# A change to a kernel

A Trainium2 kernel in Tile for eight cores. Each change is traced through the code before it is run; then its result is given, and at the end why.

## The reference

~~~python
import numpy as np
import jax
import jax.numpy as jnp
def _softmax(x, axis=-1):
    return jax.nn.softmax(x, axis=axis)
def _gelu(x):
    return jax.nn.gelu(x, approximate=True)
def _silu(x):
    return jax.nn.silu(x)
def _sigmoid(x):
    return jax.nn.sigmoid(x)
def _layernorm(x, axis=-1, eps=1e-05):
    m = jnp.mean(x, axis=axis, keepdims=True)
    v = jnp.var(x, axis=axis, keepdims=True)
    return (x - m) / jnp.sqrt(v + eps)
def _scatter_add(tgt, idx, src, axis=0):
    return tgt.at[idx].add(src)
def _segment_sum(src, seg, n):
    return jax.ops.segment_sum(src, seg, n)
kernel_name = 'mk_prb_d1_jaxref_r8_dca872'
def setup_float32(seed: int=0):
    np.random.seed(seed)
    _w = jnp.asarray
    def _L0_attn_setup():
        import jax, jax.numpy as jnp
        import numpy as np
        EMB = 128
        HEADS = 16
        HEAD_SIZE = EMB // HEADS
        B, T = (2, 256)
        key = jax.random.key(0)
        k1, k2, k3 = jax.random.split(key, 3)
        x = jax.random.normal(k1, (B, T, EMB), dtype=jnp.float32)
        w_qkv = jax.random.normal(k2, (EMB, 3 * EMB), dtype=jnp.float32) * EMB ** (-0.5)
        w_proj = jax.random.normal(k3, (EMB, EMB), dtype=jnp.float32) * EMB ** (-0.5)
        b_proj = jnp.zeros((EMB,), dtype=jnp.float32)
        return {'x': x, 'w_qkv': w_qkv, 'w_proj': w_proj, 'b_proj': b_proj}
    _L0_attn_in = _L0_attn_setup()
    def _L0_ffn_setup():
        import jax, jax.numpy as jnp
        import numpy as np
        HIDDEN = 128
        INTER = 512
        N_EXPERTS = 8
        TOP_K = 2
        INIT_STD = 0.02
        key = jax.random.key(0)
        ks = jax.random.split(key, 6)
        x = jax.random.normal(ks[0], (2, 128, HIDDEN), dtype=jnp.float32)
        Wg = jax.random.normal(ks[1], (N_EXPERTS, HIDDEN), dtype=jnp.float32) * INIT_STD
        W1 = jax.random.normal(ks[2], (N_EXPERTS, HIDDEN, INTER), dtype=jnp.float32) * INIT_STD
        b1 = jnp.zeros((N_EXPERTS, INTER), dtype=jnp.float32)
        W2 = jax.random.normal(ks[3], (N_EXPERTS, INTER, HIDDEN), dtype=jnp.float32) * INIT_STD
        b2 = jnp.zeros((N_EXPERTS, HIDDEN), dtype=jnp.float32)
        return {'x': x, 'Wg': Wg, 'W1': W1, 'b1': b1, 'W2': W2, 'b2': b2}
    _L0_ffn_in = _L0_ffn_setup()
    _d = {'L0_attn_x': _L0_attn_in['x'], 'L0_attn_w_qkv': _L0_attn_in['w_qkv'], 'L0_attn_w_proj': _L0_attn_in['w_proj'], 'L0_attn_b_proj': _L0_attn_in['b_proj'], 'L0_ffn_Wg': _L0_ffn_in['Wg'], 'L0_ffn_W1': _L0_ffn_in['W1'], 'L0_ffn_b1': _L0_ffn_in['b1'], 'L0_ffn_W2': _L0_ffn_in['W2'], 'L0_ffn_b2': _L0_ffn_in['b2']}
    _x0 = _d['L0_attn_x']
    _d['L0_attn_x'] = jax.random.normal(jax.random.fold_in(jax.random.key(0), 1), (4, 1024, 128), dtype=_x0.dtype)
    del _x0
    return _d
def reference_float32(L0_attn_x, L0_attn_w_qkv, L0_attn_w_proj, L0_attn_b_proj, L0_ffn_Wg, L0_ffn_W1, L0_ffn_b1, L0_ffn_W2, L0_ffn_b2):
    def _L0_attn_ref(x, w_qkv, w_proj, b_proj):
        import jax, jax.numpy as jnp
        import numpy as np
        EMB = 128
        HEADS = 16
        HEAD_SIZE = EMB // HEADS
        B, T = (2, 256)
        Bb, Tt, C = x.shape
        qkv = x @ w_qkv
        q, k, v = jnp.split(qkv, 3, axis=-1)
        q = q.reshape(Bb, Tt, HEADS, HEAD_SIZE).transpose(0, 2, 1, 3)
        k = k.reshape(Bb, Tt, HEADS, HEAD_SIZE).transpose(0, 2, 1, 3)
        v = v.reshape(Bb, Tt, HEADS, HEAD_SIZE).transpose(0, 2, 1, 3)
        scale = HEAD_SIZE ** (-0.5)
        wei = jnp.einsum('bhqd,bhkd->bhqk', q, k) * scale
        causal = jnp.tril(jnp.ones((Tt, Tt), dtype=bool))
        wei = jnp.where(causal, wei, -jnp.inf)
        wei = jax.nn.softmax(wei, axis=-1)
        out = jnp.einsum('bhqk,bhkd->bhqd', wei, v)
        out = out.transpose(0, 2, 1, 3).reshape(Bb, Tt, C)
        out = out @ w_proj + b_proj
        return out
    def _L0_ffn_ref(x, Wg, W1, b1, W2, b2):
        import jax, jax.numpy as jnp
        import numpy as np
        HIDDEN = 128
        INTER = 512
        N_EXPERTS = 8
        TOP_K = 2
        INIT_STD = 0.02
        orig_shape = x.shape
        xt = x.reshape(-1, HIDDEN)
        T = xt.shape[0]
        logits = xt @ Wg.T
        topk_logits, topk_idx = jax.lax.top_k(logits, TOP_K)
        w = jax.nn.softmax(topk_logits, axis=-1)
        rows = jnp.arange(T)[:, None]
        gates = jnp.zeros((T, N_EXPERTS), xt.dtype).at[rows, topk_idx].add(w)
        h = jnp.einsum('th,ehi->tei', xt, W1) + b1
        h = jax.nn.gelu(h, approximate=False)
        o = jnp.einsum('tei,eih->teh', h, W2) + b2
        y = jnp.einsum('te,teh->th', gates, o)
        return y.reshape(orig_shape)
    x = L0_attn_x
    xn = _layernorm(x, axis=-1)
    x = x + _L0_attn_ref(xn, L0_attn_w_qkv, L0_attn_w_proj, L0_attn_b_proj) + _L0_ffn_ref(xn, L0_ffn_Wg, L0_ffn_W1, L0_ffn_b1, L0_ffn_W2, L0_ffn_b2)
    return x
_drawn_inputs = setup_float32
def setup_float32(seed=0):
    import zlib
    import numpy as np
    out = dict(_drawn_inputs(seed))
    spreads = {'L0_attn_b_proj': (0.0, 0.1), 'L0_ffn_b1': (0.0, 0.483), 'L0_ffn_b2': (0.0, 0.1)}
    factors = {}
    for name, (base, spread) in spreads.items():
        noise = np.random.default_rng([zlib.crc32(name.encode()), seed]).standard_normal(out[name].shape)
        drawn = base * np.exp(spread * noise) if base else spread * noise
        out[name] = jnp.asarray(drawn.astype(out[name].dtype))
    for name, factor in factors.items():
        out[name] = (out[name] * factor).astype(out[name].dtype)
    return out
def setup_inputs():
    return {k: jnp.asarray(v).astype(jnp.bfloat16) for k, v in setup_float32(0).items()}
def reference(**inputs):
    out = reference_float32(**{k: v.astype(jnp.float32) for k, v in inputs.items()})
    return jax.tree.map(lambda v: v.astype(jnp.bfloat16), out)
~~~

## The kernel

This version passes the check below. Parts that the changes do not touch are left out, as marked.

~~~python
import contextlib
import concourse.bass as bass
import concourse.tile as tile
from concourse import mybir
from concourse.masks import make_identity
BF = mybir.dt.bfloat16
F32 = mybir.dt.float32
I32 = mybir.dt.int32
ACTF = mybir.ActivationFunctionType
ALU = mybir.AluOpType
ET = mybir.EngineType
AX = mybir.AxisListType
PSUM = bass.MemoryType.PSUM
SCALE = 8 ** -0.5
BOUND = 70.0
CAP = 192
def input_shard_spec():
    return {"L0_attn_x": (("core_a", "core_b"), None, None)}
def kernel(tc, ins, outs):
    nc = tc.nc
    x = ins["L0_attn_x"]
    wqkv, wproj, bproj = ins["L0_attn_w_qkv"], ins["L0_attn_w_proj"], ins["L0_attn_b_proj"]
    Wg, W1, b1, W2, b2 = (ins["L0_ffn_" + k] for k in ("Wg", "W1", "b1", "W2", "b2"))
    out = outs[0]
    with contextlib.ExitStack() as st:
        cst = st.enter_context(tc.tile_pool(name="cst", bufs=1))
        pp = st.enter_context(tc.tile_pool(name="pp", bufs=4))
        sm = st.enter_context(tc.tile_pool(name="sm", bufs=2))
        psS = st.enter_context(tc.tile_pool(name="psS", bufs=2, space=PSUM))
        psA = st.enter_context(tc.tile_pool(name="psA", bufs=1, space=PSUM))
        def misc(shape, dt, name):
            return psA.tile(shape, dt, name=name, tag="misc")
        xin = cst.tile([128, 8, 128], BF, name="xin")
# ... lines 34 to 36 left out
        wq = cst.tile([128, 384], BF, name="wq")
        nc.sync.dma_start(out=wq[:], in_=wqkv[:, :])
        nc.scalar.dma_start(out=xin[:, 4:8, :], in_=xv[1])
        wg = cst.tile([8, 128], BF, name="wg")
        nc.sync.dma_start(out=wg[:], in_=Wg[:, :])
        wp = cst.tile([128, 128], BF, name="wp")
# ... lines 43 to 45 left out
        b2p = cst.tile([9, 128], BF, name="b2p")
        nc.sync.dma_start(out=b2p[0:8, :], in_=b2[:, :])
        nc.sync.dma_start(out=b2p[8:9, :], in_=bproj[:].unsqueeze(0))
        par_sp = nc.sync.partition_id() % 2
        xo = cst.tile([128, 4, 128], BF, name="xo")
        xov = x[0].rearrange("(c p two) d -> two p c d", p=128, two=2)
        nc.sync.dma_start(out=xo[:], in_=xov[bass.ds(par_sp, 1), :, :, :].squeeze(0))
        b1s = cst.tile([8, 512], BF, name="b1s")
        nc.sync.dma_start(out=b1s[:], in_=b1[:, :])
        w1 = cst.tile([128, 8, 512], BF, name="w1")
        w2 = cst.tile([128, 8, 4, 128], BF, name="w2")
        for g in range(2):
            nc.sync.dma_start(out=w1[:, 4 * g:4 * g + 4, :], in_=W1[4 * g:4 * g + 4].rearrange("e h i -> h e i"))
            nc.sync.dma_start(out=w2[:, 4 * g:4 * g + 4], in_=W2[4 * g:4 * g + 4].rearrange("e (p k) h -> p e k h", k=4))
        b1t = cst.tile([128, 8, 4], BF, name="b1t")
        nc.sync.dma_start(out=b1t[:], in_=b1.rearrange("e (p k) -> p e k", k=4), allow_slow_non_contiguous=True)
        regs = {}
        warm = cst.tile([128, 512], BF, name="warm")
        epst = cst.tile([128, 1], F32, name="epst")
        dmy = cst.tile([128, 1], F32, name="dmy")
        iot = cst.tile([128, 258], F32, name="iot")
        nc.gpsimd.iota(iot[:], pattern=[[1, 258]], base=0, channel_multiplier=-1, allow_small_or_imprecise_dtypes=True)
        ident = cst.tile([128, 128], BF, name="ident")
        msk = cst.tile([128, 64], BF, name="msk")
        ut = cst.tile([128, 128], BF, name="ut")
        def first():
            nc.vector.memset(warm[:], 0.0)
            wps = psA.tile([128, 512], F32, name="wps", tag="acc")
            for k in range(11):
                nc.tensor.matmul(wps[:], lhsT=warm[:, 0:128], rhs=warm[:], start=True, stop=True)
            nc.vector.memset(epst[:], 1e-5)
            nc.vector.memset(dmy[:], 0.0)
            regs["v"] = nc.vector.partition_id() % 2
            regs["t"] = nc.tensor.partition_id() % 2
            nc.vector.tensor_scalar(out=ident[:], in0=iot[:, 0:128], scalar1=0.0, scalar2=None, op0=ALU.is_equal)
            nc.vector.tensor_scalar(out=msk[:], in0=iot[:, 0:130].rearrange("p (q two) -> p two q", two=2)[:, bass.ds(regs["v"], 1), 0:64].squeeze(1),
                                    scalar1=0.0, scalar2=None, op0=ALU.is_ge)
        cm = cst.tile([128, 4, 4, 4, 8], BF, name="cm")
        nc.gpsimd.memset(cm[:].bitcast(F32), 0.0)
        for j in range(4):
            nc.gpsimd.memset(cm[:, j, :, j, :], 1.0)
        vz = cst.tile([128, 8, 8, 4, 16], BF, name="vz")
        def vz_fill(g):
            nc.gpsimd.memset(vz[:, 4 * g:4 * g + 4].bitcast(F32), 0.0)
            for kb in range(4 * g, 4 * g + 4):
                nc.gpsimd.memset(vz[:, kb, :, 1:3, 8:16], 1.0)
        wv = cst.tile([128, 8, 2, 8], BF, name="wv")
# ... lines 93 to 95 left out
        ioe = cst.tile([128, 8], F32, name="ioe")
        nc.gpsimd.iota(ioe[:], pattern=[[1, 8]], base=0, channel_multiplier=0, allow_small_or_imprecise_dtypes=True)
        iop = cst.tile([128, 1], F32, name="iop")
        nc.gpsimd.iota(iop[:], pattern=[[1, 1]], base=0, channel_multiplier=1, allow_small_or_imprecise_dtypes=True)
        blk = cst.tile([128, 16], BF, name="blk")
# ... lines 101 to 104 left out
        ios = cst.tile([128, CAP, 8], BF, name="ios")
        nc.gpsimd.iota(ios[:], pattern=[[1, CAP], [0, 8]], base=0, channel_multiplier=0, allow_small_or_imprecise_dtypes=True)
        ones = cst.tile([128, 128], BF, name="ones")
        nc.gpsimd.memset(ones[:], 1.0)
        iop2 = cst.tile([128, 1], F32, name="iop2")
        nc.gpsimd.iota(iop2[0:64, :], pattern=[[1, 1]], base=128, channel_multiplier=1, allow_small_or_imprecise_dtypes=True)
        nc.gpsimd.iota(iop2[64:128, :], pattern=[[1, 1]], base=128, channel_multiplier=1, allow_small_or_imprecise_dtypes=True)
        ohe = cst.tile([8, 8, CAP], BF, name="ohe")
        nc.gpsimd.memset(ohe[:], 1.0)
        nc.gpsimd.affine_select(out=ohe[:], in_=ohe[:], pattern=[[1, 8], [0, CAP]], compare_op=ALU.is_equal, fill=0.0, base=0, channel_multiplier=-1)
        wz = cst.tile([128, 4, 128], BF, name="wz")
        def make_wz():
            nc.vector.tensor_tensor(out=wz[:], in0=cm[:].rearrange("p j a b d -> p j (a b d)"),
                                    in1=wq[:, 0:128].unsqueeze(1).broadcast_to([128, 4, 128]), op=ALU.mult)
        stt = cst.tile([128, 8, 6], F32, name="stt")
        mv = cst.tile([128, 8, 2], F32, name="mv")
        rs = cst.tile([128, 8], F32, name="rs")
        nb = cst.tile([128, 8], F32, name="nb")
        xn = cst.tile([128, 8, 128], BF, name="xn")
        xnT = cst.tile([128, 2, 512], BF, name="xnT")
        kT = cst.tile([128, 1024], BF, name="kT")
        qz = cst.tile([128, 4, 512], BF, name="qz")
        MAGIC = float(0x5f3759df - 0x400000)
        def ln_stats(*js):
            for j in js:
                nc.vector.bn_stats(out=stt[:, j, :], in_=xin[:, j, :])
            for j in js:
                nc.vector.bn_aggr(out=mv[:, j, :], in_=stt[:, j, :])
        def ln_norm_first():
            sd = sm.tile([128, 4], F32, name="sd")
# ... lines 135 to 143 left out
        w4 = cst.tile([128, 4], F32, name="w4")
        si = cst.tile([128, 4], I32, name="si")
        y0 = cst.tile([128, 4], F32, name="y0")
        ya = cst.tile([128, 4], F32, name="ya")
        t4 = cst.tile([128, 4], F32, name="t4")
        def ln_seed():
            nc.vector.tensor_scalar(out=w4[:], in0=mv[:, 4:8, 1], scalar1=1e-5, scalar2=0.5, op0=ALU.add, op1=ALU.mult)
            nc.vector.tensor_scalar(out=si[:], in0=w4[:].bitcast(I32), scalar1=1, scalar2=None, op0=ALU.logical_shift_right)
            nc.vector.tensor_scalar(out=y0[:].bitcast(I32), in0=si[:], scalar1=-1.0, scalar2=MAGIC, op0=ALU.mult, op1=ALU.add)
        def ln_newton(it):
            y, o = (y0[:], ya[:]) if it == 0 else (ya[:], rs[:, 4:8])
            nc.vector.tensor_tensor(out=t4[:], in0=y, in1=y, op=ALU.mult)
            nc.vector.tensor_tensor(out=t4[:], in0=t4[:], in1=w4[:], op=ALU.mult)
            nc.vector.scalar_tensor_tensor(out=o, in0=t4[:], scalar=1.5, in1=y, op0=ALU.subtract, op1=ALU.mult)
        def ln_norm():
            for j in range(4, 8):
                nc.vector.tensor_scalar(out=xn[:, j, :], in0=xin[:, j, :], scalar1=mv[:, j, 0:1], scalar2=rs[:, j:j + 1],
                                        op0=ALU.subtract, op1=ALU.mult)
        def xn_transpose(g):
            tp = misc([128, 512], BF, "tp")
            for j in range(4):
                nc.tensor.transpose(tp[:, 128 * j:128 * j + 128], xn[:, 4 * g + j, :], ident[:])
            return tp
        def xn_evac(g, tp):
            nc.vector.tensor_copy(out=xnT[:, g], in_=tp[:])
        def all_cols(g):
            return xnT[:, g]
        def own_cols(g, par):
            return xnT[:, g].rearrange("c (n two) -> c two n", two=2)[:, bass.ds(par, 1)].squeeze(1)
        def qk(g):
            o = 512 * g
            pk = psS.tile([128, 3, 512], F32, name="pk", tag="S")
            nc.tensor.matmul(pk[:, 0, :], lhsT=wq[:, 128:256], rhs=all_cols(g), start=True, stop=True)
            for j in range(4):
                nc.tensor.matmul(pk[:, 1 + j // 2, 256 * (j % 2):256 * (j % 2) + 256], lhsT=wz[:, j, :], rhs=own_cols(g, regs["t"]), start=True, stop=True)
            return pk
        def qk_evac(g, pk):
            o = 512 * g
            nc.vector.tensor_copy(out=kT[:, o:o + 512], in_=pk[:, 0, :])
            for u in range(2):
                nc.scalar.copy(out=qz[:, 2 * u:2 * u + 2, 256 * g:256 * g + 256], in_=pk[:, 1 + u, :].rearrange("p (j n) -> p j n", j=2))
        def qk_late(g):
            o = 512 * g
            pk = misc([128, 512], F32, "pkl")
            nc.tensor.matmul(pk[:], lhsT=wq[:, 128:256], rhs=all_cols(g), start=True, stop=True)
            nc.vector.tensor_copy(out=kT[:, o:o + 512], in_=pk[:])
            for u in range(2):
                pk = misc([128, 2, 256], F32, "pkq")
                for j in range(2):
                    nc.tensor.matmul(pk[:, j, :], lhsT=wz[:, 2 * u + j, :], rhs=own_cols(g, regs["t"]), start=True, stop=True)
                nc.vector.tensor_copy(out=qz[:, 2 * u:2 * u + 2, 256 * g:256 * g + 256], in_=pk[:])
        def vv(g):
            o = 512 * g
            pv = misc([128, 4, 128], F32, "pv")
            for k in range(4):
                nc.tensor.matmul(pv[:, k, :], lhsT=all_cols(g)[:, 128 * k:128 * k + 128], rhs=wv[:].rearrange("c a s d -> c (a s d)"), start=True, stop=True)
            nc.vector.tensor_copy(out=vz[:, 4 * g:4 * g + 4, :, 1:3, 0:8].rearrange("p k a s d -> p (k a) s d"),
                                  in_=pv[:].rearrange("p k (a s d) -> p (k a) s d", s=2, d=8))
        xq = cst.tile([128, 512], BF, name="xq")
        gt = cst.tile([128, 4, 9], F32, name="gt")
        gT = cst.tile([9, 512], BF, name="gT")
        pm = cst.tile([128, 4, 8], BF, name="pm")
        sel = cst.tile([128, 4, 8], BF, name="sel")
        gb = cst.tile([128, 4, 9], BF, name="gb")
        cnt = cst.tile([1, 1], F32, name="cnt")
        D = [cst.tile([128, CAP, 8], BF, name="D%d" % c) for c in range(4)]
        xno = cst.tile([128, 4, 128], BF, name="xno")
        xg = cst.tile([128, 8, CAP], BF, name="xg")
        gs = cst.tile([128, 12], F32, name="gs")
        pT = cst.tile([8, 512], BF, name="pT")
        pb = cst.tile([128, 8, 512], BF, name="pb")
        pr = cst.tile([128, 4, 512], BF, name="pr")
        GT = cst.tile([128, 12, 512], BF, name="GT")
        osb = cst.tile([128, 12, 128], BF, name="osb")
        pdr = nc.dram_tensor("pos_rows", [8, 512], BF)
        unsafe = cst.tile([1, 1], I32, name="unsafe")
        def gating():
            for g in range(2):
                nc.vector.tensor_copy(out=xq[:, 256 * g:256 * g + 256], in_=own_cols(g, regs["v"]))
            wgT = cst.tile([128, 8], BF, name="wgT")
            tg = misc([128, 8], BF, "tg")
            nc.tensor.transpose(tg[:], wg[:], ident[0:8, 0:8])
            nc.vector.tensor_copy(out=wgT[:], in_=tg[:])
            pg = misc([128, 4, 8], F32, "pg")
            for c in range(4):
                nc.tensor.matmul(pg[:, c, :], lhsT=xq[:, 128 * c:128 * (c + 1)], rhs=wgT[:], start=True, stop=True)
            lg = cst.tile([128, 4, 8], F32, name="lg")
            nc.vector.tensor_copy(out=lg[:], in_=pg[:])
            mx = cst.tile([128, 4, 8], F32, name="mx")
            mi = cst.tile([128, 4, 8], mybir.dt.uint32, name="mi")
            for c in range(4):
                nc.vector.max(out=mx[:, c, :], in_=lg[:, c, :])
                nc.vector.max_index(out=mi[:, c, :], in_max=mx[:, c, :], in_values=lg[:, c, :])
            mif = cst.tile([128, 4, 2], F32, name="mif")
            nc.vector.tensor_copy(out=mif[:], in_=mi[:, :, 0:2])
            dl = cst.tile([128, 4], F32, name="dl")
            nc.vector.tensor_tensor(out=dl[:], in0=mx[:, :, 1], in1=mx[:, :, 0], op=ALU.subtract)
            ed = cst.tile([128, 4], F32, name="ed")
            nc.scalar.activation(out=ed[:], in_=dl[:], func=ACTF.Exp)
            wt = cst.tile([128, 4, 2], F32, name="wt")
            e1 = cst.tile([128, 4], F32, name="e1")
            nc.vector.tensor_scalar(out=e1[:], in0=ed[:], scalar1=1.0, scalar2=None, op0=ALU.add)
            nc.vector.reciprocal(out=wt[:, :, 0], in_=e1[:])
            nc.vector.tensor_tensor(out=wt[:, :, 1], in0=wt[:, :, 0], in1=ed[:], op=ALU.mult)
            nc.gpsimd.memset(gt[:], 1.0)
            oh = cst.tile([128, 2, 4, 8], F32, name="oh")
            og = cst.tile([128, 2, 4, 8], F32, name="og")
            for k in range(2):
                nc.vector.tensor_tensor(out=oh[:, k], in0=ioe[:].unsqueeze(1).broadcast_to([128, 4, 8]),
                                        in1=mif[:, :, k].unsqueeze(2).broadcast_to([128, 4, 8]), op=ALU.is_equal)
                nc.vector.tensor_tensor(out=og[:, k], in0=oh[:, k], in1=wt[:, :, k].unsqueeze(2).broadcast_to([128, 4, 8]), op=ALU.mult)
            nc.vector.tensor_tensor(out=gt[:, :, 0:8], in0=og[:, 0], in1=og[:, 1], op=ALU.add)
            nc.vector.tensor_copy(out=gb[:], in_=gt[:])
            tgt = misc([9, 512], BF, "tgt")
            for c in range(4):
                nc.tensor.transpose(tgt[:, 128 * c:128 * (c + 1)], gb[:, c, :], ident[:])
            nc.vector.tensor_copy(out=gT[:], in_=tgt[:])
            nc.vector.tensor_scalar(out=ut[:], in0=iot[:, 0:128], scalar1=0.0, scalar2=None, op0=ALU.is_ge)
            nc.vector.tensor_tensor(out=sel[:], in0=oh[:, 0], in1=oh[:, 1], op=ALU.add)
            pc = misc([128, 5, 8], F32, "pc")
            nc.tensor.matmul(pc[:, 0:4, :], lhsT=ut[:], rhs=sel[:], start=True, stop=False, skip_group_check=True)
            for c in range(4):
                nc.tensor.matmul(pc[:, c + 1:5, :], lhsT=ones[:], rhs=sel[:, c, :].unsqueeze(1).broadcast_to([128, 4 - c, 8]),
                                 start=False, stop=(c == 3), skip_group_check=True)
            pmf = cst.tile([128, 4, 8], F32, name="pmf")
            nc.vector.tensor_tensor(out=pmf[:], in0=pc[:, 0:4, :], in1=sel[:], op=ALU.mult)
            nc.vector.tensor_reduce(out=cnt[:], in_=pc[0:1, 4, :], axis=AX.X, op=ALU.max)
            nc.vector.tensor_scalar(out=pm[:], in0=pmf[:], scalar1=-1.0, scalar2=250.0, op0=ALU.add, op1=ALU.min)
        def dispatch():
            tpm = misc([8, 512], BF, "tpm")
            for c in range(4):
                nc.tensor.transpose(tpm[:, 128 * c:128 * (c + 1)], pm[:, c, :], ident[:])
            nc.vector.tensor_copy(out=pT[:], in_=tpm[:])
            nc.sync.dma_start(out=pdr[:, :], in_=pT[:])
            nc.sync.dma_start(out=pb[:], in_=pdr[:, :].unsqueeze(0).broadcast_to([128, 8, 512]))
            prv = pdr[:, :].rearrange("(u v) n -> v u n", v=2)
            for v in range(2):
                nc.sync.dma_start(out=pr[64 * v:64 * v + 64], in_=prv[v].unsqueeze(0).broadcast_to([64, 4, 512]))
            txo = misc([128, 4, 128], BF, "txo")
            for c in range(4):
                nc.tensor.transpose(txo[:, c, :], xq[:, 128 * c:128 * c + 128], ident[:])
            nc.vector.tensor_copy(out=xno[:], in_=txo[:])
            for c in range(4):
                nc.vector.tensor_tensor(out=D[c][:], in0=ios[:], in1=pm[:, c, :].unsqueeze(1).broadcast_to([128, CAP, 8]), op=ALU.is_equal)
        def dispatch_mm():
            for b in range(3):
                px = misc([128, 64, 8], F32, "px")
                for c in range(4):
                    nc.tensor.matmul(px[:], lhsT=xno[:, c, :], rhs=D[c][:, 64 * b:64 * b + 64, :], start=(c == 0), stop=(c == 3))
                nc.vector.tensor_copy(out=xg[:, :, 64 * b:64 * b + 64].rearrange("p e s -> p s e"), in_=px[:])
        def slot_gates():
            gsp = misc([128, 12], F32, "gsp")
            for e in range(8):
                for c in range(4):
                    nc.tensor.matmul(gsp[:, e:e + 1], lhsT=D[c][:, 0:128, e], rhs=gb[:, c, e:e + 1], start=(c == 0), stop=(c == 3))
            for e in range(8):
                v, t = e % 2, 8 + e // 2
                for c in range(4):
                    nc.tensor.matmul(gsp[64 * v:64 * v + 64, t:t + 1], lhsT=D[c][:, 128:CAP, e], rhs=gb[:, c, e:e + 1], start=(c == 0), stop=(c == 3),
                                     tile_position=(0, 64 * v))
            nc.vector.tensor_copy(out=gs[:], in_=gsp[:])
        def make_GT():
            nc.vector.tensor_scalar(out=GT[:, 0:8, :], in0=pb[:], scalar1=iop[:, 0:1], scalar2=None, op0=ALU.is_equal)
            nc.vector.tensor_scalar(out=GT[:, 8:12, :], in0=pr[:], scalar1=iop2[:, 0:1], scalar2=None, op0=ALU.is_equal)
        gel = [cst.tile([128, 4, CAP], BF, name="gel%d" % e) for e in range(8)]
        def up(e):
            ph = psS.tile([128, 3, 512], F32, name="ph", tag="S")
            for k in range(4):
                o = ph[:, k // 2, CAP * (k % 2):CAP * (k % 2) + CAP]
                nc.tensor.matmul(o, lhsT=b1s[:].rearrange("e (p k) -> e k p", k=4)[:, k, :], rhs=ohe[:, e, :], start=True, stop=False)
                nc.tensor.matmul(o, lhsT=w1[:, e, :].rearrange("h (p k) -> h k p", k=4)[:, k, :], rhs=xg[:, e, :], start=False, stop=True)
            return ph
        def gelu(e, ph):
            nc.scalar.activation(out=gel[e][:].rearrange("p (a b) s -> p a (b s)", b=2), in_=ph[:, 0:2, 0:2 * CAP], func=ACTF.Gelu)
        def down(q):
            po = misc([128, 4, 128], F32, "po")
            for a in range(4):
                t = 4 * q + a
                if t < 8:
                    for k in range(4):
                        nc.tensor.matmul(po[:, a, :], lhsT=gel[t][:, k, 0:128], rhs=w2[:, t, k, :], start=(k == 0), stop=(k == 3))
                else:
                    for v in range(2):
                        e = 2 * (t - 8) + v
                        for k in range(4):
                            nc.tensor.matmul(po[64 * v:64 * v + 64, a, :], lhsT=gel[e][:, k, 128:CAP], rhs=w2[:, e, k, :], start=(k == 0), stop=(k == 3),
                                             tile_position=(0, 64 * v))
            nc.vector.tensor_tensor(out=osb[:, 4 * q:4 * q + 4, :], in0=po[:], in1=gs[:, 4 * q:4 * q + 4].unsqueeze(2).broadcast_to([128, 4, 128]), op=ALU.mult)
        def guard():
            am = cst.tile([128, 6], F32, name="am")
            for j in range(4):
                nc.vector.tensor_reduce(out=am[:, j:j + 1], in_=qz[:, j, :], axis=AX.X, op=ALU.max, apply_absolute_value=True)
            nc.vector.tensor_reduce(out=am[:, 4:5], in_=kT[:], axis=AX.X, op=ALU.max, apply_absolute_value=True)
            nc.vector.tensor_reduce(out=am[:, 5:6], in_=am[:, 0:4], axis=AX.X, op=ALU.max)
            qk1 = cst.tile([128, 1], BF, name="qk1")
            nc.vector.tensor_tensor(out=qk1[:], in0=am[:, 4:5], in1=am[:, 5:6], op=ALU.mult)
            ph = misc([1, 16], F32, "phb")
            nc.tensor.matmul(ph[:], lhsT=qk1[:], rhs=blk[:], start=True, stop=True)
            bm = cst.tile([1, 1], F32, name="bm")
            nc.vector.tensor_reduce(out=bm[:], in_=ph[:], axis=AX.X, op=ALU.max)
            ok = cst.tile([1, 2], F32, name="ok")
            nc.vector.tensor_scalar(out=ok[:, 0:1], in0=bm[:], scalar1=BOUND / SCALE, scalar2=None, op0=ALU.is_le)
            nc.vector.tensor_scalar(out=ok[:, 1:2], in0=cnt[:], scalar1=CAP + 0.5, scalar2=None, op0=ALU.is_le)
            nc.vector.tensor_tensor(out=ok[:, 0:1], in0=ok[:, 0:1], in1=ok[:, 1:2], op=ALU.mult)
            nc.vector.tensor_scalar(out=unsafe[:], in0=ok[:, 0:1], scalar1=0.0, scalar2=None, op0=ALU.is_equal)
        SEG = [(0, 256), (256, 128), (384, 128)]
        def banks_of(sg):
            f = [([(i, j, k, 128 * k, 128) for k in range(4)], 512, None) for j in range(4) for i in range(4)]
            if sg == 0:
                return ([([(i, j, 3, 0, 64), (i, j, 1, 64, 192), (i, j, 0, 256, 256)], 512, "X") for j in range(4) for i in range(4)]
# ... lines 354 to 358 left out
        def sets_of(sg):
            b = banks_of(sg)
            return [b[a:a + 3] for a in range(0, len(b), 3)]
        def do_S(sg, s):
            ps = psS.tile([128, 3, 512], F32, name="ps", tag="S")
            q1 = sum(SEG[sg])
            for k in range(max(len(l[0]) for l in s)):
                for b, l in enumerate(s):
                    if k < len(l[0]):
                        i, j, kb, col, n = l[0][k]
                        nc.tensor.matmul(ps[:, b, col:col + n], lhsT=kT[32 * i:32 * i + 32, 128 * kb:128 * kb + 128],
                                         rhs=qz[32 * i:32 * i + 32, j, q1 - n:q1], start=True, stop=True)
            return ps
        def runs(s):
            b = 0
            while b < len(s):
                e = b
                while e < len(s) and s[e][1:] == s[b][1:]:
                    e += 1
                yield b, e, s[b][1], s[b][2]
                b = e
        def do_exp(sg, s, ps):
            pt = pp.tile([128, 3, 512], BF, name="pt", tag="pt")
# ... lines 382 to 416 left out
        oT = [cst.tile([128, 128], BF, name="oT%d" % c) for c in range(4)]
        def attn_out(sg, acc):
            nq = SEG[sg][1]
            ncq = nq // 128
            aS = sm.tile([128, 2, 2, 128], BF, name="aS")
# ... lines 422 to 427 left out
            tq = misc([128, 32, 16], BF, "tq") if sg < 2 else psS.tile([128, 32, 16], BF, name="tq2", tag="S")
# ... lines 429 to 433 left out
            rec = sm.tile([128, 32], F32, name="rec")
            nc.vector.reciprocal(out=rec[:, 0:n], in_=tq[:, 0:n, 8])
            on = sm.tile([128, 32, 8], BF, name="on")
            nc.vector.tensor_tensor(out=on[:, 0:n], in0=tq[:, 0:n, 0:8], in1=rec[:, 0:n].unsqueeze(2).broadcast_to([128, n, 8]), op=ALU.mult)
            to = misc([128, 2, 128], BF, "to") if sg < 2 else psS.tile([128, 2, 128], BF, name="to2", tag="S")
# ... lines 439 to 442 left out
        yb = cst.tile([128, 4, 128], BF, name="yb")
        def combine_pre(c):
            py = misc([128, 128], F32, "py")
            nc.tensor.matmul(py[:], lhsT=ident[:], rhs=xo[:, c, :], start=True, stop=False)
            nc.tensor.matmul(py[:], lhsT=gT[:, 128 * c:128 * c + 128], rhs=b2p[:], start=False, stop=False)
            for t in range(12):
                nc.tensor.matmul(py[:], lhsT=GT[:, t, 128 * c:128 * c + 128], rhs=osb[:, t, :], start=False, stop=False)
            return py
        def combine_post(c, py):
            nc.tensor.matmul(py[:], lhsT=oT[c][:], rhs=wp[:], start=False, stop=True)
            nc.vector.tensor_copy(out=yb[:, c, :], in_=py[:])
        def slow():
            nmask = cst.tile([128, 1024], F32, name="nmask")
            kq = cst.tile([128, 1024], F32, name="kq")
            ysl = cst.tile([128, 4, 128], F32, name="ysl")
            sS = cst.tile([128, 1024], F32, name="sS")
            pS = cst.tile([128, 1024], BF, name="pS")
            pTs = cst.tile([128, 8, 128], BF, name="pTs")
            s4 = cst.tile([128, 4], F32, name="s4")
            qa = cst.tile([128, 512], BF, name="qa")
            qc = cst.tile([128, 128], BF, name="qc")
            qh = cst.tile([128, 128], BF, name="qh")
            osl = cst.tile([128, 128], BF, name="osl")
            oTs = cst.tile([128, 128], BF, name="oTs")
            vs = cst.tile([128, 8, 16, 8], BF, name="vs")
            bs = cst.tile([128, 16], F32, name="bs")
            gsx = cst.tile([128, 4, 512], BF, name="gsx")
            b1f = cst.tile([128, 8, 4], F32, name="b1f")
            nc.vector.tensor_copy(out=b1f[:], in_=b1t[:])
            for jh in range(2):
                nc.vector.tensor_copy(out=bs[:, 8 * jh:8 * jh + 8].rearrange("p (i jl) -> p i jl", jl=2),
                                      in_=blk[:].rearrange("p (i jh jl) -> p jh i jl", i=4, jh=2)[:, jh])
                for i in range(4):
                    for jl in range(2):
                        nc.vector.tensor_copy(out=vs[:, :, 8 * jh + 2 * i + jl, :], in_=vz[:, :, 2 * i + jh, 2 - jl, 0:8])
            nc.vector.tensor_tensor(out=qa[:], in0=qz[:, 0, :], in1=qz[:, 1, :], op=ALU.add)
            nc.vector.tensor_tensor(out=qa[:], in0=qa[:], in1=qz[:, 2, :], op=ALU.add)
            nc.vector.tensor_tensor(out=qa[:], in0=qa[:], in1=qz[:, 3, :], op=ALU.add)
            for a in range(4):
                nc.vector.tensor_scalar(out=kq[:, 256 * a:256 * a + 256], in0=iot[:, bass.ds(1 - regs["v"], 256)], scalar1=iop[:, 0:1], scalar2=256.0 * a - 1.0,
                                        op0=ALU.subtract, op1=ALU.add)
            nc.vector.memset(ysl[:], 0.0)
            gsl = cst.tile([128, 4, 8], F32, name="gsl")
            b1e = cst.tile([128, 4], F32, name="b1e")
            nc.vector.tensor_copy(out=gsl[:], in_=gt[:, :, 0:8])
            with tc.For_i(0, 8, 1) as e:
                nc.vector.tensor_copy(out=b1e[:], in_=b1f[:, bass.ds(e, 1), :].squeeze(1))
                w1e = w1[:, bass.ds(e, 1), :].squeeze(1).rearrange("h (p k) -> h k p", k=4)
                for hf in range(2):
                    ph = psS.tile([128, 3, 512], F32, name="phs", tag="S")
                    for q in range(2):
                        nc.tensor.matmul(ph[:, q, :], lhsT=w1e[:, 2 * hf + q, :], rhs=xq[:], start=True, stop=True)
                        nc.scalar.activation(out=gsx[:, 2 * hf + q, :], in_=ph[:, q, :], func=ACTF.Gelu, bias=b1e[:, 2 * hf + q:2 * hf + q + 1])
                for c in range(4):
                    po = misc([128, 128], F32, "pos")
                    for ic in range(4):
                        nc.tensor.matmul(po[:], lhsT=gsx[:, ic, 128 * c:128 * c + 128], rhs=w2[:, bass.ds(e, 1), ic, :].squeeze(1), start=(ic == 0), stop=(ic == 3))
                    nc.vector.scalar_tensor_tensor(out=ysl[:, c, :], in0=po[:], scalar=gsl[:, c, bass.ds(e, 1)], in1=ysl[:, c, :], op0=ALU.mult, op1=ALU.add)
            with tc.For_i(0, 4, 1) as c:
                nc.vector.tensor_scalar(out=nmask[:], in0=kq[:], scalar1=0.0, scalar2=-1e30, op0=ALU.is_gt, op1=ALU.mult)
                nc.vector.tensor_scalar(out=kq[:], in0=kq[:], scalar1=-256.0, scalar2=None, op0=ALU.add)
                nc.vector.tensor_copy(out=qc[:], in_=qa[:, bass.ds(128 * c, 128)])
                with tc.For_i(0, 16, 1) as s:
                    nc.vector.tensor_scalar(out=qh[:], in0=qc[:], scalar1=bs[:, bass.ds(s, 1)], scalar2=None, op0=ALU.mult)
                    ps = psS.tile([128, 3, 512], F32, name="pss", tag="S")
# ... lines 508 to 526 left out
                py = misc([128, 128], F32, "pys")
                nc.tensor.matmul(py[:], lhsT=ident[:], rhs=xo[:, bass.ds(c, 1), :].squeeze(1), start=True, stop=False)
                nc.tensor.matmul(py[:], lhsT=gT[:, bass.ds(128 * c, 128)], rhs=b2p[:], start=False, stop=False)
                nc.tensor.matmul(py[:], lhsT=oTs[:], rhs=wp[:], start=False, stop=True)
                yc = ysl[:, bass.ds(c, 1), :].squeeze(1)
                nc.vector.tensor_tensor(out=yc, in0=yc, in1=py[:], op=ALU.add)
            nc.vector.tensor_copy(out=xo[:], in_=ysl[:])
            nc.vector.memset(gs[:], 0.0)
            nc.vector.memset(gT[:], 0.0)
            nc.vector.memset(wp[:], 0.0)
            nc.vector.memset(qz[:], 0.0)
            for c in range(3):
                nc.vector.memset(oT[c][:], 0.0)
        class Attn:
            def __init__(self):
                self.todo = [(sg, s) for sg in range(3) for s in sets_of(sg)]
                self.first = [next(n for n, t in enumerate(self.todo) if t[0] == sg) for sg in range(3)]
                self.n = 0
                self.ps = None
                self.acc = None
            def run(self, upto, prefetch=True):
                while self.n < upto:
                    n, (sg, s) = self.n, self.todo[self.n]
                    ps = self.ps if self.ps is not None else do_S(sg, s)
                    self.ps = None
                    if n in self.first:
                        self.acc = psA.tile([128, 512], F32, name="acc", tag="acc")
                    pt = do_exp(sg, s, ps)
                    if n + 1 < len(self.todo) and (n + 1 < upto or prefetch):
                        self.ps = do_S(*self.todo[n + 1])
                    do_PV(sg, s, pt, self.acc)
                    if n + 1 in self.first:
                        attn_out(sg, self.acc)
                    self.n += 1
        def send(cc, every, sem, c):
            return cc.remote_dma_broadcast_einops(every[:].rearrange("p b t f -> p (b t) f"), yb[:, c, :], remote_sem=sem, repeat="R p f -> S p R f")
        def recv_store(cc, every, sem, inc, c):
            cc.wait_inc(sem, inc, acquire=[every[:]])
            nc.sync.dma_start(out=out[:, 256 * c:256 * c + 256, :].rearrange("b (p t) d -> p b (t d)", t=2),
                              in_=every[:].rearrange("p b t f -> p b (t f)"))
        at = Attn()
        total = len(at.todo)
        with tc.manual_schedule(engines={ET.DVE, ET.PE, ET.Activation}):
# ... lines 570 to 572 left out
            make_wz()
            tp = xn_transpose(0)
            ln_stats(5)
            xn_evac(0, tp)
            pk = qk(0)
            ln_stats(6, 7)
            ln_seed()
            qk_evac(0, pk)
            vv(0)
            at.ps = do_S(0, at.todo[0][1])
            ln_newton(0)
            ln_newton(1)
            ln_norm()
            tp = xn_transpose(1)
            xn_evac(1, tp)
            at.run(1)
            qk_late(1)
            at.run(2)
            vv(1)
        at.run(3)
        gating()
        dispatch()
        at.run(5)
        guard()
        at.run(at.first[1])
        dispatch_mm()
        slot_gates()
        make_GT()
        at.run(at.first[2], prefetch=False)
        flag = nc.values_load(unsafe[0:1, 0:1], min_val=0, max_val=1)
        with tc.If(flag != 0, preferred_fallthrough_block=False):
            slow()
        for e in range(8):
            gelu(e, up(e))
        every = [cst.tile([128, 4, 2, 128], BF, name="every%d" % c) for c in range(4)]
        with tc.collective(replica_groups=[list(range(8))], shared_outs=[e[:] for e in every], sems=4) as cc:
            sems = cc.sems
            at.run(at.first[2] + 2)
            for q in range(3):
                down(q)
                at.run(at.n + 1)
            for c in range(4):
                if c == 3:
                    at.run(total - 1)
                py = combine_pre(c)
                if c == 3:
# ... lines 619 to 626 left out
~~~

## The check

Each version is built for the chip and then run in the instruction-level simulator with its race detector on. The run must end, and the outputs must be finite and agree with the reference within bounds. A version can fail by a data race, a semaphore race, a deadlock, NaN or inf, wrong values, a read of memory that it has not written, or a refusal by the build. The simulator fills memory that was never written with NaN and refuses most reads of bytes that still belong to an earlier tile. Tile gives a tile its slot at its first write; tiles of one tag take their slots in the order in which the code first writes them, while other ready work may be reordered; a deadlock over slots is found when the kernel is built.

## Change 1, to the kernel above

~~~diff
--- before.py
+++ after.py
@@ -56,9 +56,7 @@
         w2 = cst.tile([128, 8, 4, 128], BF, name="w2")
         for g in range(2):
             nc.sync.dma_start(out=w1[:, 4 * g:4 * g + 4, :], in_=W1[4 * g:4 * g + 4].rearrange("e h i -> h e i"))
-            nc.sync.dma_start(out=w2[:, 4 * g:4 * g + 4], in_=W2[4 * g:4 * g + 4].rearrange("e (p k) h -> p e k h", k=4))
-        b1t = cst.tile([128, 8, 4], BF, name="b1t")
-        nc.sync.dma_start(out=b1t[:], in_=b1.rearrange("e (p k) -> p e k", k=4), allow_slow_non_contiguous=True)
+            nc.sync.dma_start(out=w2[:, 4 * g:4 * g + 4], in_=W2[4 * g:4 * g + 4].rearrange("e (k p) h -> p e k h", p=128))
         regs = {}
         warm = cst.tile([128, 512], BF, name="warm")
         epst = cst.tile([128, 1], F32, name="epst")
@@ -70,13 +68,13 @@
         ut = cst.tile([128, 128], BF, name="ut")
         def first():
             nc.vector.memset(warm[:], 0.0)
+            regs["t"] = nc.tensor.partition_id() % 2
             wps = psA.tile([128, 512], F32, name="wps", tag="acc")
-            for k in range(11):
+            for k in range(9):
                 nc.tensor.matmul(wps[:], lhsT=warm[:, 0:128], rhs=warm[:], start=True, stop=True)
             nc.vector.memset(epst[:], 1e-5)
             nc.vector.memset(dmy[:], 0.0)
             regs["v"] = nc.vector.partition_id() % 2
-            regs["t"] = nc.tensor.partition_id() % 2
             nc.vector.tensor_scalar(out=ident[:], in0=iot[:, 0:128], scalar1=0.0, scalar2=None, op0=ALU.is_equal)
             nc.vector.tensor_scalar(out=msk[:], in0=iot[:, 0:130].rearrange("p (q two) -> p two q", two=2)[:, bass.ds(regs["v"], 1), 0:64].squeeze(1),
                                     scalar1=0.0, scalar2=None, op0=ALU.is_ge)
@@ -209,13 +207,14 @@
         D = [cst.tile([128, CAP, 8], BF, name="D%d" % c) for c in range(4)]
         xno = cst.tile([128, 4, 128], BF, name="xno")
         xg = cst.tile([128, 8, CAP], BF, name="xg")
-        gs = cst.tile([128, 12], F32, name="gs")
+        gbx = cst.tile([128, 8, 512], BF, name="gbx")
+        grx = cst.tile([128, 4, 512], BF, name="grx")
         pT = cst.tile([8, 512], BF, name="pT")
         pb = cst.tile([128, 8, 512], BF, name="pb")
         pr = cst.tile([128, 4, 512], BF, name="pr")
         GT = cst.tile([128, 12, 512], BF, name="GT")
         osb = cst.tile([128, 12, 128], BF, name="osb")
-        pdr = nc.dram_tensor("pos_rows", [8, 512], BF)
+        pdr = [nc.dram_tensor("slot_rows%d" % k, [8, 512], BF) for k in range(2)]
         unsafe = cst.tile([1, 1], I32, name="unsafe")
         def gating():
             for g in range(2):
@@ -274,11 +273,12 @@
             for c in range(4):
                 nc.tensor.transpose(tpm[:, 128 * c:128 * (c + 1)], pm[:, c, :], ident[:])
             nc.vector.tensor_copy(out=pT[:], in_=tpm[:])
-            nc.sync.dma_start(out=pdr[:, :], in_=pT[:])
-            nc.sync.dma_start(out=pb[:], in_=pdr[:, :].unsqueeze(0).broadcast_to([128, 8, 512]))
-            prv = pdr[:, :].rearrange("(u v) n -> v u n", v=2)
-            for v in range(2):
-                nc.sync.dma_start(out=pr[64 * v:64 * v + 64], in_=prv[v].unsqueeze(0).broadcast_to([64, 4, 512]))
+            for dr, src, full, half in ((pdr[0], pT[:], pb, pr), (pdr[1], gT[0:8, :], gbx, grx)):
+                nc.sync.dma_start(out=dr[:, :], in_=src)
+                nc.sync.dma_start(out=full[:], in_=dr[:, :].unsqueeze(0).broadcast_to([128, 8, 512]))
+                prv = dr[:, :].rearrange("(u v) n -> v u n", v=2)
+                for v in range(2):
+                    nc.sync.dma_start(out=half[64 * v:64 * v + 64], in_=prv[v].unsqueeze(0).broadcast_to([64, 4, 512]))
             txo = misc([128, 4, 128], BF, "txo")
             for c in range(4):
                 nc.tensor.transpose(txo[:, c, :], xq[:, 128 * c:128 * c + 128], ident[:])
@@ -291,27 +291,19 @@
                 for c in range(4):
                     nc.tensor.matmul(px[:], lhsT=xno[:, c, :], rhs=D[c][:, 64 * b:64 * b + 64, :], start=(c == 0), stop=(c == 3))
                 nc.vector.tensor_copy(out=xg[:, :, 64 * b:64 * b + 64].rearrange("p e s -> p s e"), in_=px[:])
-        def slot_gates():
-            gsp = misc([128, 12], F32, "gsp")
-            for e in range(8):
-                for c in range(4):
-                    nc.tensor.matmul(gsp[:, e:e + 1], lhsT=D[c][:, 0:128, e], rhs=gb[:, c, e:e + 1], start=(c == 0), stop=(c == 3))
-            for e in range(8):
-                v, t = e % 2, 8 + e // 2
-                for c in range(4):
-                    nc.tensor.matmul(gsp[64 * v:64 * v + 64, t:t + 1], lhsT=D[c][:, 128:CAP, e], rhs=gb[:, c, e:e + 1], start=(c == 0), stop=(c == 3),
-                                     tile_position=(0, 64 * v))
-            nc.vector.tensor_copy(out=gs[:], in_=gsp[:])
         def make_GT():
             nc.vector.tensor_scalar(out=GT[:, 0:8, :], in0=pb[:], scalar1=iop[:, 0:1], scalar2=None, op0=ALU.is_equal)
             nc.vector.tensor_scalar(out=GT[:, 8:12, :], in0=pr[:], scalar1=iop2[:, 0:1], scalar2=None, op0=ALU.is_equal)
+        def gate_GT():
+            nc.vector.tensor_tensor(out=GT[:, 0:8, :], in0=GT[:, 0:8, :], in1=gbx[:], op=ALU.mult)
+            nc.vector.tensor_tensor(out=GT[:, 8:12, :], in0=GT[:, 8:12, :], in1=grx[:], op=ALU.mult)
         gel = [cst.tile([128, 4, CAP], BF, name="gel%d" % e) for e in range(8)]
         def up(e):
             ph = psS.tile([128, 3, 512], F32, name="ph", tag="S")
             for k in range(4):
                 o = ph[:, k // 2, CAP * (k % 2):CAP * (k % 2) + CAP]
-                nc.tensor.matmul(o, lhsT=b1s[:].rearrange("e (p k) -> e k p", k=4)[:, k, :], rhs=ohe[:, e, :], start=True, stop=False)
-                nc.tensor.matmul(o, lhsT=w1[:, e, :].rearrange("h (p k) -> h k p", k=4)[:, k, :], rhs=xg[:, e, :], start=False, stop=True)
+                nc.tensor.matmul(o, lhsT=b1s[:, 128 * k:128 * k + 128], rhs=ohe[:, e, :], start=True, stop=False)
+                nc.tensor.matmul(o, lhsT=w1[:, e, 128 * k:128 * k + 128], rhs=xg[:, e, :], start=False, stop=True)
             return ph
         def gelu(e, ph):
             nc.scalar.activation(out=gel[e][:].rearrange("p (a b) s -> p a (b s)", b=2), in_=ph[:, 0:2, 0:2 * CAP], func=ACTF.Gelu)
@@ -328,13 +320,23 @@
                         for k in range(4):
                             nc.tensor.matmul(po[64 * v:64 * v + 64, a, :], lhsT=gel[e][:, k, 128:CAP], rhs=w2[:, e, k, :], start=(k == 0), stop=(k == 3),
                                              tile_position=(0, 64 * v))
-            nc.vector.tensor_tensor(out=osb[:, 4 * q:4 * q + 4, :], in0=po[:], in1=gs[:, 4 * q:4 * q + 4].unsqueeze(2).broadcast_to([128, 4, 128]), op=ALU.mult)
+            nc.vector.tensor_copy(out=osb[:, 4 * q:4 * q + 4, :], in_=po[:])
         def guard():
             am = cst.tile([128, 6], F32, name="am")
-            for j in range(4):
-                nc.vector.tensor_reduce(out=am[:, j:j + 1], in_=qz[:, j, :], axis=AX.X, op=ALU.max, apply_absolute_value=True)
-            nc.vector.tensor_reduce(out=am[:, 4:5], in_=kT[:], axis=AX.X, op=ALU.max, apply_absolute_value=True)
-            nc.vector.tensor_reduce(out=am[:, 5:6], in_=am[:, 0:4], axis=AX.X, op=ALU.max)
+            qa = cst.tile([128, 512], BF, name="qa")
+            kk = cst.tile([128, 1024], BF, name="kk")
+            for g in range(2):
+                nc.gpsimd.tensor_tensor(out=kk[:, 512 * g:512 * g + 512], in0=kT[:, 512 * g:512 * g + 512], in1=kT[:, 512 * g:512 * g + 512], op=ALU.mult)
+            nc.gpsimd.tensor_tensor(out=qa[:], in0=qz[:, 0, :], in1=qz[:, 1, :], op=ALU.add)
+            nc.gpsimd.tensor_tensor(out=qa[:], in0=qa[:], in1=qz[:, 2, :], op=ALU.add)
+            nc.gpsimd.tensor_tensor(out=qa[:], in0=qa[:], in1=qz[:, 3, :], op=ALU.add)
+            nc.gpsimd.tensor_tensor(out=qa[:], in0=qa[:], in1=qa[:], op=ALU.mult)
+            for t, w in ((kk, 512), (qa, 256)):
+                while w >= 64:
+                    nc.vector.tensor_tensor(out=t[:, 0:w], in0=t[:, 0:w], in1=t[:, w:2 * w], op=ALU.max)
+                    w //= 2
+            nc.vector.tensor_reduce(out=am[:, 4:5], in_=kk[:, 0:64], axis=AX.X, op=ALU.max)
+            nc.vector.tensor_reduce(out=am[:, 5:6], in_=qa[:, 0:64], axis=AX.X, op=ALU.max)
             qk1 = cst.tile([128, 1], BF, name="qk1")
             nc.vector.tensor_tensor(out=qk1[:], in0=am[:, 4:5], in1=am[:, 5:6], op=ALU.mult)
             ph = misc([1, 16], F32, "phb")
@@ -342,7 +344,7 @@
             bm = cst.tile([1, 1], F32, name="bm")
             nc.vector.tensor_reduce(out=bm[:], in_=ph[:], axis=AX.X, op=ALU.max)
             ok = cst.tile([1, 2], F32, name="ok")
-            nc.vector.tensor_scalar(out=ok[:, 0:1], in0=bm[:], scalar1=BOUND / SCALE, scalar2=None, op0=ALU.is_le)
+            nc.vector.tensor_scalar(out=ok[:, 0:1], in0=bm[:], scalar1=(BOUND / SCALE) ** 2 / 8 if BOUND > 0 else -1.0, scalar2=None, op0=ALU.is_le)
             nc.vector.tensor_scalar(out=ok[:, 1:2], in0=cnt[:], scalar1=CAP + 0.5, scalar2=None, op0=ALU.is_le)
             nc.vector.tensor_tensor(out=ok[:, 0:1], in0=ok[:, 0:1], in1=ok[:, 1:2], op=ALU.mult)
             nc.vector.tensor_scalar(out=unsafe[:], in0=ok[:, 0:1], scalar1=0.0, scalar2=None, op0=ALU.is_equal)
@@ -459,7 +461,7 @@
             pS = cst.tile([128, 1024], BF, name="pS")
             pTs = cst.tile([128, 8, 128], BF, name="pTs")
             s4 = cst.tile([128, 4], F32, name="s4")
-            qa = cst.tile([128, 512], BF, name="qa")
+            qa = cst.tile([128, 512], BF, name="qas")
             qc = cst.tile([128, 128], BF, name="qc")
             qh = cst.tile([128, 128], BF, name="qh")
             osl = cst.tile([128, 128], BF, name="osl")
@@ -468,7 +470,10 @@
             bs = cst.tile([128, 16], F32, name="bs")
             gsx = cst.tile([128, 4, 512], BF, name="gsx")
             b1f = cst.tile([128, 8, 4], F32, name="b1f")
-            nc.vector.tensor_copy(out=b1f[:], in_=b1t[:])
+            tb = misc([128, 4, 8], BF, "tb")
+            for k in range(4):
+                nc.tensor.transpose(tb[:, k, :], b1s[:, 128 * k:128 * k + 128], ident[0:8, 0:8])
+            nc.vector.tensor_copy(out=b1f[:], in_=tb[:].rearrange("p k e -> p e k"))
             for jh in range(2):
                 nc.vector.tensor_copy(out=bs[:, 8 * jh:8 * jh + 8].rearrange("p (i jl) -> p i jl", jl=2),
                                       in_=blk[:].rearrange("p (i jh jl) -> p jh i jl", i=4, jh=2)[:, jh])
@@ -487,11 +492,11 @@
             nc.vector.tensor_copy(out=gsl[:], in_=gt[:, :, 0:8])
             with tc.For_i(0, 8, 1) as e:
                 nc.vector.tensor_copy(out=b1e[:], in_=b1f[:, bass.ds(e, 1), :].squeeze(1))
-                w1e = w1[:, bass.ds(e, 1), :].squeeze(1).rearrange("h (p k) -> h k p", k=4)
+                w1e = w1[:, bass.ds(e, 1), :].squeeze(1)
                 for hf in range(2):
                     ph = psS.tile([128, 3, 512], F32, name="phs", tag="S")
                     for q in range(2):
-                        nc.tensor.matmul(ph[:, q, :], lhsT=w1e[:, 2 * hf + q, :], rhs=xq[:], start=True, stop=True)
+                        nc.tensor.matmul(ph[:, q, :], lhsT=w1e[:, 256 * hf + 128 * q:256 * hf + 128 * q + 128], rhs=xq[:], start=True, stop=True)
                         nc.scalar.activation(out=gsx[:, 2 * hf + q, :], in_=ph[:, q, :], func=ACTF.Gelu, bias=b1e[:, 2 * hf + q:2 * hf + q + 1])
                 for c in range(4):
                     po = misc([128, 128], F32, "pos")
@@ -531,7 +536,8 @@
                 yc = ysl[:, bass.ds(c, 1), :].squeeze(1)
                 nc.vector.tensor_tensor(out=yc, in0=yc, in1=py[:], op=ALU.add)
             nc.vector.tensor_copy(out=xo[:], in_=ysl[:])
-            nc.vector.memset(gs[:], 0.0)
+            nc.vector.memset(gbx[:], 0.0)
+            nc.vector.memset(grx[:], 0.0)
             nc.vector.memset(gT[:], 0.0)
             nc.vector.memset(wp[:], 0.0)
             nc.vector.memset(qz[:], 0.0)
@@ -575,28 +581,28 @@
             ln_stats(5)
             xn_evac(0, tp)
             pk = qk(0)
-            ln_stats(6, 7)
-            ln_seed()
+            ln_stats(6)
             qk_evac(0, pk)
             vv(0)
             at.ps = do_S(0, at.todo[0][1])
-            ln_newton(0)
-            ln_newton(1)
-            ln_norm()
-            tp = xn_transpose(1)
-            xn_evac(1, tp)
-            at.run(1)
-            qk_late(1)
-            at.run(2)
-            vv(1)
+        ln_stats(7)
+        at.run(1)
+        ln_seed()
+        ln_newton(0)
+        ln_newton(1)
+        ln_norm()
+        tp = xn_transpose(1)
+        xn_evac(1, tp)
+        at.run(2)
+        qk_late(1)
         at.run(3)
+        vv(1)
         gating()
         dispatch()
         at.run(5)
         guard()
         at.run(at.first[1])
         dispatch_mm()
-        slot_gates()
         make_GT()
         at.run(at.first[2], prefetch=False)
         flag = nc.values_load(unsafe[0:1, 0:1], min_val=0, max_val=1)
~~~

### Trace

1. The diff, hunk by hunk.
 - (a) `w2` load: `e (p k) h` becomes `e (k p) h`; `b1t` and its DMA go.
 - (b) `first()`: `regs["t"]` moves up, and the warm-up matmuls go from 11 to 9 (tag "acc").
 - (c) Tiles: `gs` goes; `gbx` [128,8,512] and `grx` [128,4,512] are new; `pdr` becomes two DRAM tensors.
 - (d) `dispatch`: a loop writes rows of `pT` and `gT[0:8]` to DRAM and broadcasts them into `pb`/`pr` and `gbx`/`grx`.
 - (e) `slot_gates` goes (tag misc); `gate_GT` is defined; `up` takes contiguous slices of `b1s` and `w1`.
 - (f) `down`: the multiply by `gs` becomes a plain copy into `osb`.
 - (g) `guard`: squares and sums on GpSimd, then a max tree on VectorE; new `qa`, `kk`; new bound.
 - (h) `slow`: `qa` is named "qas"; `b1f` comes from transposes into misc tile `tb`; `w1e` slices change; `gbx` and `grx` are zeroed instead of `gs`.
 - (i) Main sequence: the manual block is shorter, the second half of the norm moves later, and the call `slot_gates()` goes.

2. Hunk (a) with `up`, `down` and `slow`. Do the inter indices still agree? In `up`, `w1[:, e, 128 * k:128 * k + 128]` gives partition p of chunk k the index 128k+p, and `b1s[:, 128 * k:128 * k + 128]` gives the same. `w2` with `(k p)`, p=128, holds row 128k+p at [p, e, k]. k=0, p=5 is 5 on all three; k=3, p=127 is 511 on all three. In `slow`, 256hf+128q = 128(2hf+q), the chunk put in `gsx[:, 2*hf+q]`; `tb[:, k, :]` is the transpose of `b1s` chunk k, so `b1f[p, e, k]` = b1[e, 128k+p]. They agree. The source of the DMA has strides p 128, e 65536, k 16384, h 1; four k make one e, and the last dim is contiguous.

3. Who still uses the removed names? `b1t` was read only by the `b1f` copy, which is replaced. `gs` was read by `down` and zeroed in `slow`; both are replaced. No printed reader remains. Part of `slow` is left out and is not guessed at.

4. Hunk (b): `regs["t"]` is first used in `qk(0)` through `own_cols`, after `first()` in the order of use that the printed lines show. The nine matmuls write `wps` from `warm`, which was memset before them. Nothing reads `wps` in print. Closed.

5. Hunk (d): are `gT` rows written before the DMA reads them? `gating()` ends its `gT` part with `nc.vector.tensor_copy(out=gT[:], in_=tgt[:])`, and `dispatch()` follows. The DRAM write precedes the broadcast reads of the same `dr`, and each pair has its own tensor. The Trainium skill's page on DMA warns that DMAs on one queue are not ordered, so the wait has to come from Tile, which tracks write-to-read dependencies and makes all semaphores; the code gives `dr` as a named tensor on both sides. `half` for v=0 covers experts 0,2,4,6 on partitions 0–63 and v=1 covers 1,3,5,7 on 64–127, as `pr` needs. Shapes match: `dr` [8,512] from [8,512].

6. Hunk (g): ranges. For `kk`, w = 512, 256, 128, 64: the last trip takes max of 0:64 and 64:128, then `kk[:, 0:64]` is reduced. For `qa`, w = 256, 128, 64. Every element is covered. `am` columns 0–3 are unwritten, and only 4 and 5 are read. GpSimd operands `kT`, `qz`, `kk`, `qa` are all SBUF, legal there. `kT` and `qz` are fully written by `qk_evac(0)` and `qk_late(1)`, which precede `guard()`. In-place max uses equal start partitions, so the mixed-quadrant hazard is absent.
 Is the bound sound? |Σqk| ≤ sqrt(8 Σ k²q²), so Σ ≤ (70/0.3536)²/8, about 4900. With q and k near unit scale, maxima near 3.5 to 4 give 8·150 to 8·256, at most about 2050. The flag stays 0 and `slow` is not taken.

7. Hunk (i): does an early attention step need group 1? Segment 0 reads key blocks up to 3 in the printed bank list and queries 0:256, so `kT[:, 0:512]` and `qz[..., 0:256]`, written by `qk_evac(0)`. Some lines of `banks_of` and all of `do_PV` are left out. Segment 0 has 16 banks, 6 sets of at most 3, so `at.run(3)` with prefetch touches set 3, still segment 0. `qk_late(1)` and `vv(1)` come before `at.run(at.first[1])`. `ln_stats(7)` precedes `ln_seed`, which reads `mv[:, 4:8, 1]`; stats for 4 to 6 come earlier or in the left-out lines. Slots: tag misc has one buffer, and each tile (`tp`, `pkl`, `pkq`, `pv`) is evacuated before the next is first written. Tag S has two buffers; a prefetched `ps` is consumed by the next `do_exp`. No cycle appears.

8. Space. New bytes per partition are 8192 + 4096 + 2048 + 1024 = 15 KiB. The printed tiles sum to about 175–180 KB with the pools, against roughly 208 KiB usable. It fits by a wide margin.

9. Hunks (c), (e), (f): where are the gates applied now? Before, `down` scaled each slot by `gs`. Now `down` has `nc.vector.tensor_copy(out=osb[:, 4 * q:4 * q + 4, :], in_=po[:])`, with no gate. The gate was meant to enter through `gate_GT`, which computes `in0=GT[:, 0:8, :], in1=gbx[:], op=ALU.mult`. Who calls it? The new main sequence runs `dispatch_mm()`, `make_GT()`, `at.run(at.first[2], prefetch=False)`, `flag = ...`. The following printed lines call `slow()`, `gelu(e, up(e))`, `down(q)`, `combine_pre(c)` and nothing else of the kind. Could a left-out line call it? Those lines are not in the diff, so they are the same as before, and before the name did not exist. The last hunk's header counts 28 new lines, and 28 are printed. So `gate_GT` is never called, and `gbx` and `grx` are written and never read.

10. Consequence. `combine_pre` multiplies `osb` by a 0/1 `GT`, so each token receives o₁+o₂ in place of g₁o₁+g₂o₂. The b2 term is still gated, through `gT`. Size: logits have std about 0.02·√128 = 0.23, so the two gates lie near 0.55 and 0.45. h has std about √(0.226²+0.483²) = 0.53, gelu(h) is near 0.33 rms, and o is near 0.02·√512·0.33 = 0.15. The error per element is roughly 0.5·√2·0.15, about 0.1 rms, with maxima several times that, against outputs of rms a little over 1. That is near 10 percent, far above bf16 rounding. Everything stays finite: empty slots hold gelu of a bias and are never selected, since unselected tokens have position −1.

11. Does anything earlier stop the run? An unread tile written by a DMA is in itself no race. In `slow`, zeroing `gbx` after `make_GT` would no longer suppress the fast path either, but that branch is not taken on these inputs.

12. Weighing. The layouts, the DRAM round trip, the guard and the reordering all close. The missing call to `gate_GT()` is certain on every schedule and removes the gates from the expert outputs. The forecast is finite wrong values; the remaining doubt is the looseness of the bounds.

Verdict before the run: it gives wrong values (chance of passing: 4 in 100).

### Result

The version gave wrong values.

~~~text
AssertionError: relative error 9.612481e-02 > 2e-2
assert 0.09612480572453239 < 0.02
~~~

## Trying a fix

Steps 9 and 10 found this fault. The message's 9.612481e-02, against the limit of 2e-2, matches the near 10 percent forecast there for `osb` left ungated by `down`. The repair must call `gate_GT()` before `combine_pre`, and after the `If`, so that the zeros that `slow` writes to `gbx` and `grx` reach `GT`.

~~~diff
--- before.py
+++ after.py
@@ -609,4 +609,5 @@
         with tc.If(flag != 0, preferred_fallthrough_block=False):
             slow()
+        gate_GT()
         for e in range(8):
             gelu(e, up(e))
~~~

`GT` then holds each token's gate at its slot, in the same expert order on both sides: tile e for `gbx`, expert 2u+v on half v for `grx`. A gate already in bf16 times 0 or 1 is exact. No tile, slot or PSUM bank is added, and Tile orders the multiply after `make_GT`, the broadcasts and the branch. What remains is an error elsewhere, in the new layouts or left-out lines, that 9.6e-02 hid; that seems unlikely. Chance of passing: 93 in 100.

The patched version passed the check.

The run confirms that the gates were what the output lacked; the patched version was not run on a chip. The patch cures the fault and gives up nothing of the change. The check does not show whether the branch with `slow` was taken. So the zeros of `gbx` and `grx` reaching `GT` rest on the placement of the call, and the new guard and the transposes into `tb` were not tested alone.

## Why change 1 failed

The deciding rule comes from the code and the reference: each expert output must be multiplied by its gate exactly once on the way to the sum. Before the change, the `gs` multiply in `down` did this on the only path from `po` to `osb`, so no copy of `po` into `osb` could go ungated. A chip would compute the same wrong sum.

The trace in hindsight. Step 9 decided it, by searching for a caller of `gate_GT` and matching the hunk header's 28 new lines to the 28 printed. Step 7 has one false count: the printed `return ([` of `banks_of(0)` opens a parenthesis that the printed line does not close, so its list goes on in the left-out lines, and 16 banks in 6 sets is not the whole of segment 0. Its conclusion stands, since further banks at the end of the list leave set 3 in segment 0. Both versions reached the comparison of values, so step 8's finding that the tiles fit and step 7's finding of no slot cycle held at build. That `slow` is not taken (step 6) rests on an estimate of the maxima and leaves out the flag's other condition, that `cnt` is at most `CAP + 0.5`; neither result shows the flag. Steps 3, 4 and 7 lean partly on left-out lines; steps 3 and 7 say so, and step 4 speaks only of what is printed. Step 11's second fault, zeroing `gbx` without effect, is absent from the patched version, where `gate_GT()` follows the `If`.

To carry over. When a change moves a scale factor from one stage into a new helper, look for the helper's call between the tile it scales being made and that tile's first use, and count the factor exactly once on the way to the output.
